# A change to a kernel

A Trainium2 kernel in raw Bass. Each change is traced through the code before it is run; then its result is given, and at the end why.

## The inputs

From the reference program:

~~~python
kernel_name = 'mk_perceiver_d1_seqx_r2_679ff5'
~~~

The reference program's inputs, by name, type and shape:

~~~text
x: float32 [16, 64, 512]
ctx_1024: float32 [16, 1601, 512]
L0_xattn_w_q: float32 [512, 512]
L0_xattn_w_kv: float32 [512, 64]
L0_xattn_w_concat: float32 [512, 512]
L0_attn_W_in: float32 [2112, 512]
L0_attn_dw_weight: float32 [1024, 4]
L0_attn_dw_bias: float32 [1024]
L0_attn_W_bc: float32 [4096, 1024]
L0_attn_W_out: float32 [512, 1024]
L0_attn_skip: float32 [1024]
L0_attn_A_log: float32 [32, 32]
L0_attn_dt_bias: float32 [32]
L0_ffn_prototypes: float32 [32, 512]
L0_ffn_B: float32 [32, 16, 512]
L0_ffn_A: float32 [32, 512, 16]
L0_ffn_bias: float32 [32, 512]
L0_ffn_temp: float32 []
~~~

## The kernel

This version passes the check below. Parts that the changes do not touch are left out, as marked.

~~~python
import numpy as np
import concourse.bass as bass
from concourse import mybir
from contextlib import ExitStack
F32 = mybir.dt.float32
F16 = mybir.dt.float16
U32 = mybir.dt.uint32
ALU = mybir.AluOpType
ACT = mybir.ActivationFunctionType
AX = mybir.AxisListType
P = 128
B, T, D = 16, 64, 512
TOK = B * T
NKEY = 1601
H, DH = 16, 32
DC = D // P
KT = -(-NKEY // P)
BLK = [(0, 401)] + [(401 + 400 * i, 400) for i in range(3)]
KB = 401
DI, SH, SN = 1024, 32, 32
VC = DI // P
NG = 8
HT = TOK // 2
HB = B // 2
PG = 4
NPASS = NG // PG
NS = PG * HB
TH = T // 2
HC = TH * HB
SUB = 2 * NPASS
CHUNK = T // PG
NP, RK = 32, 16
XS, WS = 16.0, 256.0
UNS = 1.0 / (XS * WS)
MS = 256.0
SC = 1.0 / (XS * XS * DH ** 0.5)
EPS = 1e-5
CH = D * D // P
HCHUNKS = 2 + 2 * NG + 2 + 2
NCHUNK = 4 + HCHUNKS
SEQ = [0, 1] + 2 * list(range(2, 2 + HCHUNKS)) + [2 + HCHUNKS, 3 + HCHUNKS]
FIRST, PIECES = 4, 2 * NCHUNK
UNITS = 16
ITEMS = UNITS + 1
EARLY = 2
UNITS_AT = (2, 1, 1, 1, 1, 2, 2, 1, 1, 2, 0, 0, 0)
KV_AT, Q_AT, V_AT, TURN_AT = (0, 5), 9, 12, 10
XG = ((0, 2), (2, 4), (4, 8))
QG = [(0, 1, 0, 4), (1, 1, 0, 4), (2, 2, 0, 2), (2, 2, 2, 2)] + [(t0, 2, m, 1) for t0 in (4, 6) for m in range(4)]
PVB, SIDE = 2, 3
QBANK = (2, 4)
CONST_AT = (11, 10)
VBANK = ((0, 1, 4, 5), (4, 5))
DS, AS = 4096.0, 16.0
LOG1P = [(-1.0) ** (k + 1) / k for k in range(1, 9)]
def wait(eng, sem, n):
    if isinstance(n, int) and n <= 0:
        return
    eng.wait_ge(sem, n)
def build(nc, x_in, ctx_in, w_in, wkv_in, wp_in, proto_in, protot_in, bias_in, conv_in, dwb_in, skip_in, alog_in,
          dtb_in, temp_in, out):
    es = ExitStack()
    with es:
        def sb(name, shape, dt=F32):
            return es.enter_context(nc.sbuf_tensor(name, shape, dt))
        def sem(name):
            return es.enter_context(nc.semaphore(name))
# ... lines 68 to 95 left out
        arena = sb("arena", [P, words])
        cursor = [0]
        def carve(n, dt=F32):
            a = cursor[0]
            cursor[0] += n
            assert cursor[0] <= words, cursor
            v = arena[:, a:a + n]
            return v if dt == F32 else v.bitcast(dt)
# ... lines 104 to 126 left out
        vh = carve(VC * HT // 2, F16).rearrange("p (v t) -> p v t", v=VC)
# ... lines 128 to 152 left out
        xn_b = t2
        gtmp = bt
        prod = kk[0:64, 0:HT + HB]
        prod_inv = d[0:64, 0, :]
# ... lines 157 to 184 left out
        ps = es.enter_context(nc.psum_tensor("ps", [P, 8, 512], F32))
        rows16 = nc.dram_tensor("norm_rows", (P, HT), F32, kind="Internal").ap()
        x16 = nc.dram_tensor("xn_half", (2, P, DC * HT), F16, kind="Internal").ap()
        w16 = nc.dram_tensor("w16", (NCHUNK, 2, P, CH), F16, kind="Internal").ap()
# ... lines 189 to 223 left out
        s_det, s_dinv = sem("determinant"), sem("inverse_determinant")
        s_bt, s_k, s_kk, s_yp, s_yv = sem("b_ready"), sem("kernel_products"), sem("kernel_masked"), sem("y_products"), sem("y_ready")
        s_ct = sem("c_ready")
        s_kh, s_ye = sem("kernels_of_two_heads"), sem("y_of_even_batches")
        s_gp, s_gs, s_gy, s_ghi, s_glo = sem("gate_products"), sem("gate_silu"), sem("gated"), sem("gated_hi"), sem("gated_lo")
        s_oq, s_op, s_xo = sem("out_first_half"), sem("out_products"), sem("x2")
        s_xx, s_pb = sem("x_squares"), sem("p2_broadcast")
# ... lines 231 to 236 left out
        LN = {4: (xn_c, (4, 5)), 5: (xn_c, (0, 1))}
        def cat_bank(t):
            return t % 2
        def one_batch(a, b):
            return a.rearrange("p (t b) -> p b t", b=HB)[:, b, :]
        def later_spread(hf, g):
            u = SUB * hf + 2 + g // 2
            return u if g % 2 == 1 and u < 2 * SUB else None
        def units_before(kt):
            return EARLY + sum(UNITS_AT[:kt])
        def q_group(b):
            return max(i for i, (t0, _, _, _) in enumerate(QG) if t0 <= b // 2)
        def q_bank(i):
            return QBANK[i] if i < 2 else SIDE
        def kv_bank(b, p):
            return 6 if (b, p) == (0, 1) else SIDE
# ... lines 253 to 257 left out
        def chunk_at(half, n):
            return 2 + half * HCHUNKS + n
# ... lines 260 to 272 left out
        def last_group(s):
            half, n = divmod(s - 2, HCHUNKS)
            if s >= 2 and half < 2 and 2 <= n < 2 + 2 * NG and n % 2 == 1:
                return NG * half + (n - 2) // 2
        def weights_there(pe, s):
            if s < 2:
                pe.wait_ge(s_wlo, 2)
            else:
                pe.wait_ge(s_w16[s % 2], 32 * (s // 2))
        def split3(pairs):
            (ah, al), (bh, bl) = pairs
            return [(ah, bh), (ah, bl), (al, bh)]
        @block.sync
        def _(sp):
            def weight_piece(q):
                if q >= 4:
                    sp.wait_ge(s_wlo, q - 3)
                elif q >= 2:
                    sp.wait_ge(s_wql, q - 1)
                sp.dma_start(wst[:, q % 2, :], w_in[q // 2, :, (q % 2) * (CH // 2):(q % 2 + 1) * (CH // 2)]
                             ).then_inc(s_wld[q % 2], 16)
            def load_x(g):
                for t in range(*XG[g]):
                    sp.dma_start(x[:, t, :], x_in[t]).then_inc(s_x[g], 16)
            def split_out(q):
                c, r = divmod(q, 2)
                cols = slice(r * (CH // 2), (r + 1) * (CH // 2))
                sp.wait_ge(s_wlo, q - 1)
                sp.dma_start(w16[c, 0, :, cols], wh[:, 0, cols]).then_inc(s_wout[r], 16)
                sp.dma_start(w16[c, 1, :, cols], wl[:, 0, cols]).then_inc(s_wout[r], 16)
# ... lines 303 to 312 left out
            def split_some(n):
                for q in range(*n):
                    split_out(q)
                    if q + 2 < PIECES:
                        weight_piece(q + 2)
# ... lines 318 to 326 left out
            for n in range(2, len(SEQ)):
# ... lines 328 to 331 left out
                G = last_group(n - 2)
# ... lines 333 to 348 left out
        def _(pool):
            n = [0]
            def link(ins):
                n[0] += 1
                ins.then_inc(s_pool, 1)
                pool.wait_ge(s_pool, n[0])
# ... lines 355 to 395 left out
            for v in range(VC):
                pool.wait_ge(s_vhi, v + 1)
                wait(pool, s_vlo, v - 1)
                link(nc.gpsimd.tensor_scalar(t2[:, v % 2, :], val[:, v, :], XS, 0.0, ALU.mult, ALU.add))
                nc.gpsimd.tensor_tensor(vl[:, v, :], t2[:, v % 2, :], vh[:, v, :], ALU.subtract).then_inc(s_vlo, 1)
            pool.wait_ge(s_xst, 32)
            pool.wait_ge(s_gp, 8)
# ... lines 403 to 405 left out
        def _(pe):
            mm = nc.tensor.matmul
            def bank(b):
                return ps[:, b, :]
            def layer_norm(k):
                var, stdd, xnr, tr, hi, lo = ln_sems[k]
                xn, banks = LN[k]
                for i in range(4):
                    pe.wait_ge(xnr, i + 1)
                    wait(pe, hi, i - 1)
                    wait(pe, lo, i - 1)
                    for c in range(DC):
                        last = nc.tensor.transpose(bank(banks[i % 2])[:, c * P:(c + 1) * P],
                                                   xn[:, i % 2, c * P:(c + 1) * P], ident[:, :])
                    last.then_inc(tr, 1)
            pe.wait_ge(s_const, 4)
            def x_turn(i):
                pe.wait_ge(s_xn, i + 1)
                wait(pe, s_xlo, i - 1)
                for c in range(DC):
                    last = nc.tensor.transpose(bank(i % 2)[:, c * P:(c + 1) * P], xn_a[:, i % 2, c * P:(c + 1) * P], ident[:, :])
                last.then_inc(s_xt, 1)
# ... lines 428 to 454 left out
            def v_turn(b):
                pe.wait_ge(s_side, use_no["vt", b])
                pe.wait_ge(s_khi, 4 * (b + 1))
                for kt in range(KT):
                    nk = min(P, NKEY - kt * P)
                    last = nc.tensor.transpose(ps[0:nk, SIDE, 32 * kt:32 * kt + 32], vt[96:128, kt * P:kt * P + nk],
                                               ident[96:128, 96:128])
                last.then_inc(s_vt, 1)
            def unit_banks(b, n):
                wait(pe, s_itemfree, ITEMS * b + n - 1)
                return 4 + 2 * ((ITEMS * b + n) % 2)
# ... lines 466 to 479 left out
            def turn_max(b):
                o = unit_banks(b, UNITS)
                pe.wait_ge(s_mx, b + 1)
                nc.tensor.transpose(ps[0:8, o, 0:P], mx, ident[:, :]).then_inc(s_item, 1)
            def s2(b, kt, q):
                n = 2 * (KT * b + kt) + q
                nk = min(P, NKEY - kt * P)
                wait(pe, s_exp, n - 1)
                if kt == 0 and q == 0:
                    pe.wait_ge(s_itemfree, ITEMS * (b + 1))
                mm(ps[0:nk, n % 2, :], ks[b % 3][0:104, kt * P:kt * P + nk],
                   qs[0:104, b * 1024 + q * 512:b * 1024 + q * 512 + 512], start=True, stop=True).then_inc(s_s2, 1)
            def pv(b, kt):
# ... lines 493 to 499 left out
                for h, a in enumerate((vv[b % 3][0:nk, kt, :], ones[0:nk, 0:DH])):
                    for j in range(4):
                        last = mm(ps[32 * j:32 * j + 32, PVB, 256 * h:256 * h + 256].rearrange("p (c t) -> p c t", c=DC), a,
                                  pr[k % 2][0:nk, :].rearrange("p (c j t) -> p c j t", c=DC, j=4)[:, :, j, :],
                                  start=(kt == 0 and h == 0), stop=(kt == KT - 1 and h == 1))
                last.then_inc(s_pv, 1)
            def cat(t):
# ... lines 507 to 518 left out
            def turn(t):
                half, i = divmod(t, 4)
                pe.wait_ge(ln_sems[2][2], t + 1)
                if half and i == 0:
                    pe.wait_ge(ln_sems[2][4], 4)
                    pe.wait_ge(ln_sems[2][5], 4)
                for c in range(DC):
                    last = mm(bank(4 + c).rearrange("p (t b) -> p b t", b=HB)[:, 2 * i:2 * i + 2, :], xn_b[:, t % 2, c * P:(c + 1) * P],
                              ident[:, :], start=True, stop=True)
                last.then_inc(ln_sems[2][3], 1)
# ... lines 529 to 553 left out
            for b in range(B):
                for kt in range(KT):
                    nb, nkt = (b, kt + 1) if kt + 1 < KT else (b + 1, 0)
                    n = units_before(kt)
                    if nb < B:
                        s2(nb, nkt, 0)
                    if b + 1 < B and UNITS_AT[kt] > 0:
                        s1(b + 1, n)
                    if b + 2 < B and kt >= KT - EARLY:
                        s1(b + 2, kt - (KT - EARLY))
                    if nb < B:
                        s2(nb, nkt, 1)
                    if b + 2 < B:
                        if kt in KV_AT:
                            kv(b + 2, KV_AT.index(kt))
                        if kt == Q_AT and b + 2 < len(QG):
                            q_products(b + 2)
                        if kt == V_AT:
# ... lines 572 to 591 left out
            def params(hf):
                pe.wait_ge(ln_sems[2 + hf][4], 4)
                pe.wait_ge(ln_sems[2 + hf][5], 4)
                pe.wait_ge(s_cact, 2)
                pe.wait_ge(s_cdve, 3)
                xh, xl = ((xbh, xbl), (early_h, early_l))[hf]
                k = 0
                for a, b in ((wph, xh), (wph, xl), (wpl, xh)):
                    for c in range(DC):
                        last = mm(ps[64 * hf:64 * hf + 64, 3, :], a[:, c, :], b[:, c, :], start=(k == 0), stop=(k == 3 * DC - 1))
                        k += 1
                last.then_inc(s_pp, 1)
            def spread(u, m):
                wait(pe, s_bcc, 4 * u + m - 1)
                gp, j = divmod(m, 2)
                hf, p, th = u // SUB, u // 2 % NPASS, u % 2
                for k in range(2):
                    c0 = (PG * p + 2 * gp + k) * P
                    last = mm(ps[:, 6 + m % 2, HC * k:HC * (k + 1)], (sel_1, sel_a)[j][0:96, c0:c0 + P],
                              pd[0:96, hf, j, HC * th:HC * (th + 1)], start=True, stop=True)
                last.then_inc(s_bc, 1)
            def value(hf, v):
                if v == 0:
# ... lines 615 to 617 left out
                    else:
                        pe.wait_ge(s_yv, NG)
                        pe.wait_ge(s_lg, NG)
                        pe.wait_ge(s_xld, 32)
                if hf == 0 and v in (0, 1):
                    pe.wait_ge(s_x1, 7 + v)
                if hf == 0 and v == 2:
                    pe.wait_ge(ln_sems[3][4], 4)
                    pe.wait_ge(ln_sems[3][5], 4)
                wait(pe, s_cv, 8 * hf + v - len(VBANK[hf]) + 1)
                wide(hf, 0, v, bank(VBANK[hf][v % len(VBANK[hf])]), s_vp)
            def dt_turn():
                pe.wait_ge(s_pdr, 1)
                pe.wait_ge(s_pvfree, B)
                for b in range(HB):
                    bp, e = divmod(b, 2)
                    last = mm(ps[T * e:T * e + T, 2, 64 * bp:64 * bp + 64], one_batch(cp[0:64, 1, :], b),
                              ident[0:64, 0:64], start=True, stop=True)
                last.then_inc(s_dt, 1)
# ... lines 637 to 658 left out
            for hf in range(2):
# ... lines 660 to 664 left out
                def bc(g, j):
                    G = NG * hf + g
# ... lines 667 to 675 left out
                    k = 0
                    for a, b in ((hi, vh), (hi, vl), (lo, vh)):
                        for c in range(VC):
                            last = mm(bank(j), a[:, c, j % 2, :], b[:, c, :], start=(k == 0), stop=(k == 3 * VC - 1))
                            k += 1
                    last.then_inc(s_bp, 1)
                def ss(g):
                    G = NG * hf + g
                    pe.wait_ge(s_sq, 4 * G + 4)
                    wait(pe, s_lg, G)
                    for j in range(4):
                        last = mm(ps[32 * j:32 * j + 32, 4, :], head_of[:, 28 - 4 * g:60 - 4 * g], rn[:, j, :], start=True, stop=True)
                    last.then_inc(s_ss, 1)
                def values(g):
                    G = NG * hf + g
                    wait(pe, s_kk, G - 1)
                    pe.wait_ge(s_bcc, 8)
                    for b in range(HB):
                        bp, e = divmod(b, 2)
                        last = mm(ps[T * e:T * e + T, 6, bp * P:(bp + 1) * P], one_batch(val[:, g, :], b), ident[:, :],
                                  start=True, stop=True)
                    last.then_inc(s_ut, 1)
                def kernels(g):
                    G = NG * hf + g
# ... lines 700 to 717 left out
                def outputs(g):
                    G = NG * hf + g
                    pe.wait_ge(s_kk, G + 1)
                    pe.wait_ge(s_utd, G + 1)
                    wait(pe, s_yv, G)
                    for e in range(2):
                        if e:
                            pe.wait_ge(s_ye, G + 1)
                        for bp in range(4):
                            for h in range(4):
                                t0 = (2 * bp + e) * T
                                col = (h % 2) * 512 + (h // 2) * 256 + bp * T
                                last = mm(ps[32 * h:32 * h + 32, 5, t0:t0 + T],
                                          ut[g % 2][T * e:T * e + T, bp, 32 * h:32 * h + 32],
                                          kk[T * e:T * e + T, col:col + T],
                                          start=True, stop=True)
                        if e == 0:
                            last.then_inc(s_ye, 1)
                    last.then_inc(s_yp, 1)
                for g in range(NG):
                    u = later_spread(hf, g)
                    first = hf == 0 and g == 1
                    bc(g, 0)
                    if first:
# ... lines 742 to 753 left out
                    if u is not None:
                        for m in range(2, 4):
                            spread(u, m)
                    if not first:
                        bc(g, 2)
                        bc(g, 3)
                    ss(g)
                    if u is not None:
                        pe.wait_ge(s_bcc, 4 * u + 4)
                    if g:
                        pe.wait_ge(s_utc, NG * hf + g + 1)
                        kernels(g - 1)
                for v in range(VC):
                    if v == 1:
                        outputs(NG - 2)
                    if v < 4:
                        wait(pe, s_raw, 4 * NG * (hf + 1) - 3 + v)
                    elif v == 4:
                        pe.wait_ge(s_lg, NG * (hf + 1))
                    elif v == 5:
                        pe.wait_ge(s_yv, NG * hf + NG - 1)
                    else:
                        pe.wait_ge(s_gs, 8 * hf + v - 5)
                    wide(hf, 2 + 2 * NG, v, bank(v % 6), s_gp)
                    if v == 5:
                        kernels(NG - 1)
                    if v == 7:
                        pe.wait_ge(s_gs, 8 * hf + 6)
                        outputs(NG - 1)
                for q in range(2):
                    s = chunk_at(hf, 4 + 2 * NG + q)
                    weights_there(pe, s)
                    hi = wh[:, s % 2, :].rearrange("p (k n) -> p k n", k=4)
                    lo = wl[:, s % 2, :].rearrange("p (k n) -> p k n", k=4)
                    pe.wait_ge(s_ghi, 8 * hf + 4 * q + 4)
                    pe.wait_ge(s_glo, 8 * hf + 4 * q + 4)
                    if q == 0:
                        wait(pe, s_gs, 8 * (hf + 1))
                    for t in range(4):
                        if hf == 1 and q == 1 and t == 2:
                            pe.wait_ge(s_yv, 2 * NG)
                            pe.wait_ge(s_lg, 2 * NG)
                            layer_norm(4)
                        k = 0
                        for a, b in ((vh, hi), (vh, lo), (vl, hi)):
                            for c in range(4):
                                last = mm(bank(t), a[:, 4 * q + c, t * P:(t + 1) * P], b[:, c, :],
                                          start=(q == 0 and k == 0), stop=(q == 1 and k == 11))
                                k += 1
                        last.then_inc((s_oq, s_op)[q], 1)
            pe.wait_ge(s_xo, 8)
            layer_norm(5)
            pe.wait_ge(s_pb, 1)
            mm(ps[:, 6, 0:NP], ones[0:NP, :], p2d[0:NP, :], start=True, stop=True).then_inc(s_pb, 1)
            for k in (4, 5):
                pe.wait_ge(ln_sems[k][4], 4)
                pe.wait_ge(ln_sems[k][5], 4)
            for t in range(8):
                k = 0
                for a, b in ((xch, pth), (xch, ptl), (xcl, pth)):
                    for c in range(DC):
                        last = mm(ps[:, 7, t * NP:(t + 1) * NP], a[:, c, t * P:(t + 1) * P], b[:, c, :],
                                  start=(k == 0), stop=(k == 3 * DC - 1))
                        k += 1
            last.then_inc(s_xp, 1)
            sB, sA = len(SEQ) - 2, len(SEQ) - 1
            Wb = wh[:, sB % 2, :].rearrange("p (c n) -> p c n", c=DC), wl[:, sB % 2, :].rearrange("p (c n) -> p c n", c=DC)
            Wa = wh[:, sA % 2, :].rearrange("p (c n) -> p c n", c=DC), wl[:, sA % 2, :].rearrange("p (c n) -> p c n", c=DC)
            def h_tile(t):
                wait(pe, s_hw, t - 1)
                k = 0
                for a, b in ((xch, Wb[0]), (xch, Wb[1]), (xcl, Wb[0])):
                    for c in range(DC):
                        last = mm(bank(t % 2), a[:, c, t * P:(t + 1) * P], b[:, c, :], start=(k == 0), stop=(k == 3 * DC - 1))
                        k += 1
                last.then_inc(s_hp, 1)
# ... lines 830 to 862 left out
        def _(act):
            n = [0]
            f = nc.scalar.activation
            def link(ins):
                n[0] += 1
                ins.then_inc(s_act, 1)
                act.wait_ge(s_act, n[0])
            def layer_norm(k, hi_t, t0=0):
                var, stdd, xnr, tr, hi, lo = ln_sems[k]
                xn, banks = LN[k]
                tt = slice(4 * (k % 2), 4 * (k % 2) + 4)
                act.wait_ge(var, 1)
                f(std[:, tt], rstd[:, tt], ACT.Sqrt).then_inc(stdd, 1)
                for i in range(4):
                    act.wait_ge(tr, i + 1)
                    src = ps[:, banks[i % 2], :].rearrange("p (c t) -> p c t", c=DC)
                    wait(act, s_xx, t0 + i)
                    f(xsq, xn[:, i % 2, :], ACT.Square, accum_out=x2[:, t0 + i:t0 + i + 1]).then_inc(s_xx, 1)
                    f(hi_t[:, :, (t0 + i) * P:(t0 + i + 1) * P], src, ACT.Copy, scale=XS).then_inc(hi, 1)
            for dst, src in ((wp[:, :, :], wp_in), (alog[:, :], alog_in), (dtb[0:32, :], dtb_in), (dtb[64:96, :], dtb_in), (conv_w[:, :, :], conv_in),
                             (conv_b[:, :], dwb_in), (skip[:, :], skip_in)):
# ... lines 884 to 886 left out
            def x_root(g):
                act.wait_ge(s_var, g + 1)
                f(std[:, slice(*XG[g])], rstd[:, slice(*XG[g])], ACT.Sqrt).then_inc(s_std, 1)
            def x_normal(i):
                act.wait_ge(s_rs, 1 + (i > 1) + (i > 3))
                wait(act, s_xt, i - 1)
                f(xn_a[:, i % 2, :], x[:, i, :], ACT.Identity, scale=rstd[:, i:i + 1], bias=nmr[:, i:i + 1]).then_inc(s_xn, 1)
            def x_hi(i):
                act.wait_ge(s_xt, i + 1)
                f(xah[:, :, i * P:(i + 1) * P], ps[:, i % 2, :].rearrange("p (c t) -> p c t", c=DC), ACT.Copy,
                  scale=XS).then_inc(s_xhi, 1)
            def wq_hi(r):
                act.wait_ge(s_wld[r], 16)
                f(wqh[:, 2 * r:2 * r + 2, :], wst[:, r, :].rearrange("p (c n) -> p c n", c=2), ACT.Copy, scale=WS).then_inc(s_wqh, 1)
            def q_hi(i, j0, j1):
                t0, nt, m0, nm = QG[i]
                act.wait_ge(s_q, i + 1)
                for j in range(j0, j1):
                    dst = qs[0:32, :].rearrange("p (b m j t) -> p j m b t", b=B, m=4, j=4)[:, j, m0:m0 + nm, 2 * t0:2 * (t0 + nt), :]
                    last = f(dst, ps[32 * j:32 * j + 32, q_bank(i), 0:nm * nt * P].rearrange("p (m b t) -> p m b t", m=nm, b=2 * nt), ACT.Copy,
                             scale=1.0 / WS)
                if j1 == 4:
                    last.then_inc(s_qhi, 1)
# ... lines 910 to 925 left out
            def kv(b, p, r):
                if p == 0 and r == 0:
                    wait(act, s_s2, 2 * KT * (b - 2))
                    wait(act, s_vt, b)
                if r == 0:
                    act.wait_ge(s_kvp, 2 * b + p + 1)
                k0, w = BLK[2 * p + r]
                f(ks[b % 3][0:32, k0:k0 + w], ps[64 * r:64 * r + 32, kv_bank(b, p), 0:w], ACT.Copy, scale=XS)
                f(vt[96:128, k0:k0 + w], ps[64 * r + 32:64 * r + 64, kv_bank(b, p), 0:w], ACT.Copy).then_inc(s_khi, 1)
            def probs(b, kt):
                k = KT * b + kt
                nk = min(P, NKEY - kt * P)
                wait(act, s_pv, k - 1)
                for q in range(2):
                    n = 2 * k + q
                    act.wait_ge(s_s2, n + 1)
                    f(pr[k % 2][0:nk, 512 * q:512 * q + 512], ps[0:nk, n % 2, :], ACT.Exp, scale=SC).then_inc(s_exp, 1)
            def attn_hi(b):
                act.wait_ge(s_pvfree, b + 1)
                f(oth[:, :, b * T:(b + 1) * T], on[b % 2], ACT.Copy, scale=XS).then_inc(s_oh, 1)
            def scale_row(t):
                act.wait_ge(ln_sems[2][0], t + 1)
                link(f(std[:, t:t + 1], rstd[:, t:t + 1], ACT.Ln))
                f(rstd[:, t:t + 1], std[:, t:t + 1], ACT.Exp, scale=-0.5).then_inc(ln_sems[2][1], 1)
            def x_half(half, c):
                act.wait_ge(ln_sems[2][3], 4 * half + 4)
                f((xbh, early_h)[half][:, c, :], ps[:, 4 + c, :], ACT.Copy, scale=XS).then_inc(ln_sems[2 + half][4], 1)
            for p in range(2):
                for r in range(2):
# ... lines 955 to 957 left out
            f(amat[:, :], alog[:, :], ACT.Exp).then_inc(s_cact, 1)
            f(wph[:, :, :], wp[:, :, :], ACT.Copy, scale=WS).then_inc(s_cact, 1)
            f(pth[:, :, :], proto_t[:, :, :], ACT.Copy, scale=WS).then_inc(s_cact, 1)
            for i in range(4, 8):
                x_normal(i)
# ... lines 963 to 966 left out
            for b in range(B):
                for kt in range(KT):
                    probs(b, kt)
                    if b + 2 < B:
                        for p in range(2):
                            if kt in (KV_AT[p] + 1, KV_AT[p] + 2):
                                kv(b + 2, p, kt - KV_AT[p] - 1)
                        if b + 2 < len(QG) and kt == Q_AT + 1:
                            q_hi(b + 2, 0, 4)
                    if kt == 3 and b:
                        attn_hi(b - 1)
            attn_hi(B - 1)
            def params(hf):
                act.wait_ge(s_pp, hf + 1)
                act.wait_ge(s_y, 8)
                rows, o = slice(32 * hf, 32 * hf + 32), 64 * hf
                f(cp[rows, 0, :], ps[o:o + 32, 3, :], ACT.Exp, bias=dtb[o:o + 32, 0:1], scale=UNS).then_inc(s_pe1, 1)
                k = cp[rows, 3, :]
                link(f(k, ps[o + 32:o + 64, 3, :], ACT.Exp, scale=-UNS))
                link(f(k, k, ACT.Ln, bias=1.0))
                f(k, k, ACT.Exp, scale=-1.0).then_inc(s_pe1, 1)
            def spread(u, m):
                gp, j = divmod(m, 2)
                if m == 0 and u > 1:
                    act.wait_ge(s_rec, 2 * TH * u)
                act.wait_ge(s_bc, 4 * u + m + 1)
                dst = (coef if u else coef0)[:, j, :, :].rearrange("p t (g b) -> p g t b", b=HB)[:, 2 * gp:2 * gp + 2]
                f(dst, ps[:, 6 + m % 2, :].rearrange("p (g t b) -> p g t b", g=2, b=HB), ACT.Copy,
                  scale=(-1.0 / DS, 1.0 / (DS * AS))[j]).then_inc(s_bcc, 1)
            def last_tap(hf, v):
                n = len(VBANK[hf])
                act.wait_ge(s_vp, 8 * hf + v + 1)
                wait(act, s_silu, 8 * hf + v - n + 1)
                f(raw[:, v % n, :], ps[:, VBANK[hf][v % n], :], ACT.Copy, scale=conv_w[:, v, 3:4]).then_inc(s_cm, 1)
            def silu(hf, v):
                act.wait_ge(s_cv, 8 * hf + v + 1)
                f(val[:, v, :], raw[:, v % len(VBANK[hf]), :], ACT.Silu, bias=conv_b[:, v:v + 1], scale=UNS).then_inc(s_silu, 1)
                act.wait_ge(s_silu, 8 * hf + v + 1)
                f(vh[:, v, :], val[:, v, :], ACT.Copy, scale=XS).then_inc(s_vhi, 1)
            for t in range(5):
                scale_row(t)
# ... lines 1008 to 1024 left out
            for e in range(2):
                own = slice(32 * e, 32 * e + 32)
                f(growth[0:32, e, :], prod[own, 0:HT], ACT.Copy)
                last = f(growth[64:96, e, :], prod_inv[own, :], ACT.Copy)
            last.then_inc(s_grow, 1)
            act.wait_ge(s_dt, 1)
            f(dtt, ps[:, 2, 0:256].rearrange("p (b h) -> p b h", b=4), ACT.Copy, scale=-1.0).then_inc(s_dtc, 1)
            for m in range(4):
                spread(0, m)
# ... lines 1034 to 1039 left out
            for hf in range(2):
# ... lines 1041 to 1047 left out
                nc.scalar.preload_act_table_set("natural_log_exp_and_others")
                for g in range(NG):
                    G = NG * hf + g
                    u = later_spread(hf, g)
                    def norm():
                        act.wait_ge(s_ss, G + 1)
                        wait(act, s_rn, 64 * G)
                        f(rc, ps[:, 4, :], ACT.Ln, bias=tiny[:, 0:1]).then_inc(s_lg, 1)
                        act.wait_ge(s_lg, G + 1)
                        link(f(rc, rc, ACT.Exp, scale=0.5))
                        link(f(rc, rc, ACT.Ln, bias=tiny[:, 1:2]))
                        f(rc, rc, ACT.Exp, scale=-1.0).then_inc(s_rc, 1)
                    act.wait_ge(s_ut, G + 1)
                    wait(act, s_yp, G - 1)
                    f(ut[g % 2], ps[:, 6, :].rearrange("p (b i) -> p b i", b=4), ACT.Copy).then_inc(s_utc, 1)
                    if u is not None:
                        spread(u, 0)
                        spread(u, 1)
                    for j in range(4):
                        N = 4 * G + j
                        act.wait_ge(s_bp, N + 1)
                        wait(act, s_normed, G)
                        f(rn[:, j, :], ps[:, j, :], ACT.Square, scale=UNS).then_inc(s_sq, 1)
                        if j == 0 and u is not None:
                            for m in range(2, 4):
                                spread(u, m)
                        if j < 2:
                            wait(act, s_bt, G)
                        else:
                            wait(act, s_craw, G)
                        f(raw[:, j, :], ps[:, j, :], ACT.Copy, scale=UNS).then_inc(s_raw, 1)
                    norm()
                    act.wait_ge(s_det, G + 1)
                    link(f(d[:, 1, :], d[:, 1, :], ACT.Ln))
                    link(f(d[:, 1, :], d[:, 1, :], ACT.Exp, scale=-1.0))
                    f(d[:, 0, :], d[:, 1, :], ACT.Copy, scale=-1.0).then_inc(s_dinv, 1)
                for v in range(VC):
                    act.wait_ge(s_gp, 8 * hf + v + 1)
                    wait(act, s_bt, 8 * hf + 8)
                    wait(act, s_ct, 8 * hf + 8)
                    f(gate[:, v, :], ps[:, v % 6, :], ACT.Silu, scale=UNS).then_inc(s_gs, 1)
                for v in range(VC):
                    act.wait_ge(s_gy, 8 * hf + v + 1)
                    f(vh[:, v, :], gtmp[:, v % 2, :], ACT.Copy, scale=XS).then_inc(s_ghi, 1)
            layer_norm(4, xch)
            layer_norm(5, xch, 4)
            act.wait_ge(s_xx, 8)
            act.wait_ge(s_late, 32)
            f(xsq[0:NP, :], proto, ACT.Square, accum_out=p2[:, :]).then_inc(s_cact, 1)
            act.wait_ge(s_d2, 1)
            f(ds, fa, ACT.Sqrt).then_inc(s_sqd, 1)
            act.wait_ge(s_dif, 1)
            f(ew, ds, ACT.Exp, scale=nit[:, 3:4]).then_inc(s_e, 1)
            for q in range(2):
                act.wait_ge(s_wtt, q + 1)
                f(wt[0:NP, 4 * q:4 * q + 4, :], ps[0:NP, 6, :].rearrange("p (t n) -> p t n", t=4), ACT.Copy,
                  scale=XS * WS).then_inc(s_wt, 1)
            for t in range(8):
                act.wait_ge(s_ht, t + 1)
                wait(act, s_fp, t - 1)
                f(hh[:, t % 2, :, :], ps[:, 4 + t % 2, :].rearrange("p (c n) -> p c n", c=DC), ACT.Copy,
                  scale=XS).then_inc(s_hhi, 1)
        @block.vector
        def _(dve):
            n = [0]
            V = nc.vector
            def link(ins):
                n[0] += 1
                ins.then_inc(s_dve, 1)
                dve.wait_ge(s_dve, n[0])
            def moments(k, ready):
                tiles = range(4 * (k % 2), 4 * (k % 2) + 4)
                for i in tiles:
                    ready(i)
                    link(V.bn_stats(stats[:, i, :], x[:, i, :]))
                    link(V.bn_aggr(mv[:, i, :], stats[:, i, :]))
                V.tensor_scalar(rstd[:, tiles[0]:tiles[0] + 4], mv[:, tiles[0]:tiles[0] + 4, 1], EPS, None,
                                ALU.add).then_inc(ln_sems[k][0], 1)
            def normalise(k, hi_t, lo_t, t0=0):
                var, stdd, xnr, tr, hi, lo = ln_sems[k]
# ... lines 1128 to 1131 left out
                def normed(i):
                    wait(dve, tr, i - 1)
                    wait(dve, s_xx, t0 + i - 1)
                    V.tensor_scalar(xn[:, i % 2, :], x[:, x0 + i, :], mv[:, x0 + i, 0:1], rstd[:, x0 + i:x0 + i + 1],
                                    ALU.subtract, ALU.mult).then_inc(xnr, 1)
                normed(0)
                for i in range(4):
# ... lines 1139 to 1143 left out
                    cols = slice((t0 + i) * P, (t0 + i + 1) * P)
                    V.scalar_tensor_tensor(lo_t[:, :, cols], src, XS, hi_t[:, :, cols], ALU.mult,
                                           ALU.subtract).then_inc(lo, 1)
            def attn_residual(t):
                dve.wait_ge(s_y, t + 1)
                V.scalar_tensor_tensor(x[:, t, :], ps[:, cat_bank(t), :], UNS, x[:, t, :], ALU.mult, ALU.add).then_inc(s_x1, 1)
                dve.wait_ge(s_x1, t + 1)
                link(V.bn_stats(stats[:, t, :], x[:, t, :]))
                link(V.bn_aggr(mv[:, t, :], stats[:, t, :]))
                V.tensor_scalar(rstd[:, t:t + 1], mv[:, t:t + 1, 1], EPS, None, ALU.add).then_inc(ln_sems[2][0], 1)
            def attn_normal(t):
                dve.wait_ge(ln_sems[2][1], t + 1)
                wait(dve, ln_sems[2][3], t - 1)
                V.tensor_scalar(xn_b[:, t % 2, :], x[:, t, :], mv[:, t, 0:1], rstd[:, t:t + 1], ALU.subtract,
                                ALU.mult).then_inc(ln_sems[2][2], 1)
            def x_half(half, c):
                dve.wait_ge(ln_sems[2 + half][4], c + 1)
                V.scalar_tensor_tensor((xbl, early_l)[half][:, c, :], ps[:, 4 + c, :], XS, (xbh, early_h)[half][:, c, :],
                                       ALU.mult, ALU.subtract).then_inc(ln_sems[2 + half][5], 1)
            link(V.memset(tiny[:, 0:1], 1e-19))
# ... lines 1164 to 1169 left out
            def x_moments(g):
                dve.wait_ge(s_x[g], 16 * (XG[g][1] - XG[g][0]))
                for i in range(*XG[g]):
                    link(V.bn_stats(stats[:, i, :], x[:, i, :]))
                    link(V.bn_aggr(mv[:, i, :], stats[:, i, :]))
                t = slice(*XG[g])
                V.tensor_scalar(rstd[:, t], mv[:, t, 1], EPS, None, ALU.add).then_inc(s_var, 1)
            def x_scales(g):
                t = slice(*XG[g])
                dve.wait_ge(s_std, g + 1)
                link(V.reciprocal(rstd[:, t], std[:, t]))
                V.scalar_tensor_tensor(nmr[:, t], mv[:, t, 0], -1.0, rstd[:, t], ALU.mult, ALU.mult).then_inc(s_rs, 1)
            def x_lo(i):
                dve.wait_ge(s_xhi, i + 1)
                cols = slice(i * P, (i + 1) * P)
                V.scalar_tensor_tensor(xal[:, :, cols], ps[:, i % 2, :].rearrange("p (c t) -> p c t", c=DC), XS, xah[:, :, cols],
                                       ALU.mult, ALU.subtract).then_inc(s_xlo, 1)
            def wq_lo(r):
                dve.wait_ge(s_wqh, r + 1)
                V.scalar_tensor_tensor(wql[:, 2 * r:2 * r + 2, :], wst[:, r, :].rearrange("p (c n) -> p c n", c=2), WS,
                                       wqh[:, 2 * r:2 * r + 2, :], ALU.mult, ALU.subtract).then_inc(s_wql, 1)
# ... lines 1191 to 1204 left out
            def attn_lo(b):
                dve.wait_ge(s_oh, b + 1)
                cols = slice(b * T, (b + 1) * T)
                V.scalar_tensor_tensor(otl[:, :, cols], on[b % 2], XS, oth[:, :, cols], ALU.mult, ALU.subtract).then_inc(s_ol, 1)
            def k_lo(b, p):
                for r in range(2):
                    k0, w = BLK[2 * p + r]
                    dve.wait_ge(s_khi, 4 * b + 2 * p + r + 1)
                    last = V.scalar_tensor_tensor(ks[b % 3][32:64, k0:k0 + w], ps[64 * r:64 * r + 32, kv_bank(b, p), 0:w], XS,
                                                  ks[b % 3][0:32, k0:k0 + w], ALU.mult, ALU.subtract)
                if kv_bank(b, p) == SIDE:
                    last.then_inc(s_side, 1)
                cols = slice(BLK[2 * p][0], k0 + w)
                V.tensor_copy(ks[b % 3][64:96, cols], ks[b % 3][0:32, cols]).then_inc(s_kc, 1)
            def v_copy(b):
                dve.wait_ge(s_vt, b + 1)
                wait(dve, s_pv, KT * (b - 2))
                vp = ps[:, SIDE, 0:KT * 32].rearrange("p (k n) -> p k n", k=KT)
                nk = NKEY - (KT - 1) * P
                V.tensor_copy(vv[b % 3][0:nk, KT - 1, :], vp[0:nk, KT - 1, :]).then_inc(s_vv, 1)
                V.tensor_copy(vv[b % 3][:, 0:KT - 1, :], vp[:, 0:KT - 1, :]).then_inc(s_side, 1)
            def unit_max(b, n):
                dve.wait_ge(s_item, ITEMS * b + n + 1)
                o = 4 + 2 * ((ITEMS * b + n) % 2)
                V.tensor_reduce(mxp[:, n // 2, n % 2:n % 2 + 1], ps[:, o:o + 2, 0:KB], AX.XY, ALU.max).then_inc(s_itemfree, 1)
            def row_max(b):
                dve.wait_ge(s_itemfree, ITEMS * b + UNITS)
                V.tensor_reduce(mx, mxp, AX.X, ALU.max, negate=True).then_inc(s_mx, 1)
            def shift(b):
                dve.wait_ge(s_item, ITEMS * (b + 1))
                o = 4 + 2 * ((ITEMS * b + UNITS) % 2)
                V.tensor_tensor(qs[96:104, b * 1024:(b + 1) * 1024].rearrange("p (i n) -> p i n", i=8),
                                ps[0:8, o, 0:P].unsqueeze(1).to_broadcast([8, 8, P]), eye8[:, :, :],
                                ALU.mult).then_inc(s_itemfree, 1)
            def finish(b):
                dve.wait_ge(s_pv, KT * (b + 1))
                o = ps[:, PVB, :].rearrange("p (k c t) -> p k c t", k=2, c=DC)
                V.reciprocal(rl, o[:, 1]).then_inc(s_rl, 1)
                dve.wait_ge(s_rl, b + 1)
                V.tensor_tensor(on[b % 2], o[:, 0], rl, ALU.mult).then_inc(s_pvfree, 1)
# ... lines 1245 to 1299 left out
            for b in range(B):
                if b:
                    finish(b - 1)
                for kt in range(KT):
# ... lines 1304 to 1309 left out
                    if b + 2 < B:
                        for p in range(2):
                            if kt == KV_AT[p] + 3:
                                k_lo(b + 2, p)
                        if kt == Q_AT + 2 and b + 2 < len(QG):
                            q_lo(b + 2)
                        if kt == V_AT:
                            v_copy(b + 2)
                        if kt >= KT - EARLY:
                            unit_max(b + 2, kt - (KT - EARLY))
                    if b and kt == 4:
                        attn_lo(b - 1)
                    if 0 <= b - CONST_AT[0] < 5 and kt == CONST_AT[1]:
                        constants(b - CONST_AT[0])
            finish(B - 1)
# ... lines 1325 to 1372 left out
            def start(p):
                w = psi[p]
                for j, r, first in ((0, 0, 0.0), (0, 1, 1.0), (1, 0, -1.0), (1, 1, 0.0)):
                    last = V.memset(w[:, j, 0, r * NS:(r + 1) * NS], first)
                link(last)
            def recur(u, t0, n):
                w = psi[u // 2 % NPASS]
                dve.wait_ge(s_bcc, 4 * u + 4)
                for k in range(t0, t0 + n):
                    t, r = TH * (u % 2) + k, 2 * (TH * u + k)
                    V.tensor_tensor(rm.rearrange("p j (r s) -> p j r s", r=2), w[:, :, t, :].rearrange("p j (r s) -> p j r s", r=2),
                                    (coef if u else coef0)[:, :, k, :].unsqueeze(2).to_broadcast([P, 2, 2, NS]), ALU.mult).then_inc(s_rec, 1)
                    dve.wait_ge(s_rec, r + 1)
                    V.tensor_tensor(w[:, :, t + 1, :], w[:, :, t, :], rm[:, ::-1, :], ALU.add).then_inc(s_rec, 1)
                    dve.wait_ge(s_rec, r + 2)
            def conv(hf, v):
                n = len(VBANK[hf])
                dve.wait_ge(s_cm, 8 * hf + v + 1)
                o, src = raw[:, v % n, :], ps[:, VBANK[hf][v % n], :]
                for k in (2, 1, 0):
                    s = (3 - k) * HB
                    ins = V.scalar_tensor_tensor(o[:, s:HT], src[:, 0:HT - s], conv_w[:, v, k:k + 1], o[:, s:HT],
                                                 ALU.mult, ALU.add)
                    if k:
                        link(ins)
                    else:
                        ins.then_inc(s_cv, 1)
            def split_value(hf, v):
                dve.wait_ge(s_vhi, 8 * hf + v + 1)
                V.scalar_tensor_tensor(vl[:, v, :], val[:, v, :], XS, vh[:, v, :], ALU.mult, ALU.subtract).then_inc(s_vlo, 1)
            def scaled(hf, g):
                G = NG * hf + g
                dve.wait_ge(s_rc, G + 1)
                dve.wait_ge(s_grow, 1)
                V.tensor_tensor(rc, rc, growth[:, hf, :], ALU.mult).then_inc(s_rcs, 1)
# ... lines 1408 to 1417 left out
            for hf in range(2):
                def split_gated(v):
                    dve.wait_ge(s_ghi, 8 * hf + v + 1)
                    V.scalar_tensor_tensor(vl[:, v, :], gtmp[:, v % 2, :], XS, vh[:, v, :], ALU.mult, ALU.subtract).then_inc(s_glo, 1)
                if hf:
                    for v in range(VC):
# ... lines 1424 to 1427 left out
                def chunk(g, first=0, n=CHUNK):
                    at = CHUNK * (g % PG)
                    u = SUB * hf + 2 * (g // PG + 1) + at // TH
                    if u < 2 * SUB:
                        if at == 0:
                            start(u // 2 % NPASS)
                        recur(u, at % TH + first, n)
                def masked(g):
                    G = NG * hf + g
                    dve.wait_ge(s_k, G + 1)
                    wait(dve, s_yp, G)
                    V.tensor_tensor(kk.rearrange("p (n t) -> p n t", t=T),
                                    ps[:, 6:8, :].rearrange("p a (n t) -> p (a n) t", t=T),
                                    causal[:, :].unsqueeze(1).to_broadcast([P, 16, T]), ALU.mult).then_inc(s_kk, 1)
                def outputs(g):
                    G = NG * hf + g
                    dve.wait_ge(s_yp, G + 1)
                    o = val[:, g, :].rearrange("p (t b) -> p t b", b=HB)
                    V.scalar_tensor_tensor(o, o, skip[:, g:g + 1], ps[:, 5, :].rearrange("p (b t) -> p t b", b=HB), ALU.mult,
                                           ALU.add).then_inc(s_yv, 1)
                def state(g):
                    w = psi[g // PG]
                    t = slice(0, T), slice(1, T + 1)
                    def part(j, k):
                        return w[:, j, t[k], :].rearrange("p t (r g b) -> p r t g b", r=2, b=HB)[:, :, :, g % PG, :]
                    return part(0, 1), part(1, 1), part(1, 0)
                def rows(a):
                    return a.rearrange("p (t b) -> p t b", b=HB).unsqueeze(1).to_broadcast([P, 2, T, HB])
                def by_time(a):
                    return a.rearrange("p j (t b) -> p j t b", b=HB)
                def determinant(g):
                    q1, p1, _ = state(g)
                    d4 = by_time(d)
                    wait(dve, s_dinv, NG * hf + g)
                    V.tensor_tensor(d4[:, 0], p1[:, 0], q1[:, 1], ALU.mult)
                    link(V.tensor_tensor(d4[:, 1], p1[:, 1], q1[:, 0], ALU.mult))
                    V.tensor_tensor(d[:, 1, :], d[:, 1, :], d[:, 0, :], ALU.subtract).then_inc(s_det, 1)
                def vectors(g):
                    G = NG * hf + g
# ... lines 1467 to 1469 left out
                    hs = slice(32 * hf + 4 * g, 32 * hf + 4 * g + 4)
                    V.tensor_tensor(u4, u4, dtt[:, :, hs].unsqueeze(3).to_broadcast([P, 4, 4, 32]), ALU.mult).then_inc(s_utd, 1)
                    dve.wait_ge(s_rn, 64 * (G + 1))
                    V.tensor_tensor(raw, raw, rn, ALU.mult).then_inc(s_normed, 1)
                    dve.wait_ge(s_normed, G + 1)
                    wait(dve, s_k, G)
                    V.tensor_tensor(by_time(bt), p0, rows(raw[:, 0, :]), ALU.mult)
                    link(V.tensor_tensor(by_time(t2), q1, rows(raw[:, 1, :]), ALU.mult))
                    V.tensor_tensor(bt, bt, t2, ALU.add).then_inc(s_bt, 1)
                    dve.wait_ge(s_bt, G + 1)
                    V.tensor_tensor(by_time(ct), q1, rows(raw[:, 2, :]), ALU.mult)
                    V.tensor_tensor(by_time(t2), p1, rows(raw[:, 3, :]), ALU.mult).then_inc(s_craw, 1)
                    dve.wait_ge(s_craw, G + 1)
                    link(V.tensor_tensor(ct, ct, t2, ALU.subtract))
                    dve.wait_ge(s_dinv, G + 1)
                    V.tensor_tensor(ct, ct, d, ALU.mult).then_inc(s_ct, 1)
                    dve.wait_ge(s_ct, G + 1)
                determinant(0)
                if hf:
                    scaled(hf, 0)
                for g in range(NG):
                    if g == NG - 1:
                        outputs(g - 1)
                    vectors(g)
                    if g < NG - 1:
                        chunk(g)
                    else:
                        chunk(g, 0, CHUNK // 2)
                    if g + 1 < NG:
                        scaled(hf, g + 1)
                    masked(g)
                    if g + 1 < NG:
                        determinant(g + 1)
                    if 0 < g < NG - 1:
                        outputs(g - 1)
                for v in range(VC):
                    if v == 2:
                        outputs(NG - 1)
                    dve.wait_ge(s_gs, 8 * hf + v + 1)
                    if v >= 2:
                        dve.wait_ge(s_ghi, 8 * hf + v - 1)
                        dve.wait_ge(s_glo, 8 * hf + v - 1)
                    V.tensor_tensor(gtmp[:, v % 2, :].rearrange("p (b t) -> p t b", b=HB),
                                    val[:, v, :].rearrange("p (t b) -> p t b", b=HB),
                                    gate[:, v, :].rearrange("p (t b) -> p t b", b=HB), ALU.mult).then_inc(s_gy, 1)
                    if v:
                        split_gated(v - 1)
                split_gated(VC - 1)
                chunk(NG - 1, CHUNK // 2, CHUNK // 2)
                def residual(t):
                    dve.wait_ge(s_op, t + 1)
                    V.scalar_tensor_tensor(x[:, t, :], ps[:, t % 4, :], UNS, x[:, t, :], ALU.mult, ALU.add).then_inc(s_xo, 1)
                if hf == 0:
                    for t in range(4):
                        residual(t)
                else:
                    def residual_there(t):
                        residual(t)
                        dve.wait_ge(s_xo, t + 1)
                    moments(4, lambda i: dve.wait_ge(s_xo, i + 1))
                    normalise(4, xch, xcl)
                    moments(5, residual_there)
                    normalise(5, xch, xcl, 4)
            dve.wait_ge(s_xx, 8)
            dve.wait_ge(s_cact, 4)
            V.tensor_scalar(p2d[0:NP, :], ident[0:NP, 0:NP], p2[:, 0:1], None, ALU.mult).then_inc(s_pb, 1)
            dve.wait_ge(s_pb, 2)
            V.tensor_copy(p2b, ps[:, 6, 0:NP]).then_inc(s_pb, 1)
            dve.wait_ge(s_pb, 3)
            sh3 = [P, 8, NP]
            link(V.tensor_tensor(fa, p2b.unsqueeze(1).to_broadcast(sh3), x2.unsqueeze(2).to_broadcast(sh3), ALU.add))
            dve.wait_ge(s_xp, 1)
            link(V.scalar_tensor_tensor(fa, ps[:, 7, 0:8 * NP].rearrange("p (t n) -> p t n", t=8), -2.0 * UNS, fa,
                                        ALU.mult, ALU.add))
            V.tensor_scalar(fa, fa, 0.0, None, ALU.max).then_inc(s_d2, 1)
# ... lines 1545 to 1567 left out
            def weighted(t):
                dve.wait_ge(s_hp, t + 1)
                wait(dve, s_ht, t - 1)
                V.scalar_tensor_tensor(hw[:, t % 2, :].rearrange("p (n r) -> p n r", n=NP),
                                       ps[:, t % 2, :].rearrange("p (n r) -> p n r", n=NP), UNS,
                                       wn[:, t, :].unsqueeze(2).to_broadcast([P, NP, RK]), ALU.mult,
                                       ALU.mult).then_inc(s_hw, 1)
            weighted(0)
            for t in range(8):
# ... lines 1577 to 1579 left out
                wait(dve, s_fp, t - 1)
                V.scalar_tensor_tensor(hl[:, t % 2, :, :], ps[:, 4 + t % 2, :].rearrange("p (c n) -> p c n", c=DC), XS,
                                       hh[:, t % 2, :, :], ALU.mult, ALU.subtract).then_inc(s_hlo, 1)
                dve.wait_ge(s_fp, t + 1)
                V.scalar_tensor_tensor(x[:, t, :], ps[:, 2 + t % 2, :], UNS, x[:, t, :], ALU.mult, ALU.add).then_inc(s_fo, 1)
def kernel(x, ctx_1024, L0_xattn_w_q, L0_xattn_w_kv, L0_xattn_w_concat, L0_attn_W_in, L0_attn_dw_weight, L0_attn_dw_bias,
# ... lines 1586 to 1590 left out
    def lay(v, split, order, shape):
        return np.ascontiguousarray(a(v).reshape(split).transpose(order).reshape(shape))
# ... lines 1593 to 1620 left out
    args = [nc.dram_tensor("in_" + k, v.shape, mybir.dt.from_np(v.dtype), kind="ExternalInput").ap() for k, v in arrays.items()]
    out = nc.dram_tensor("out_x", (8, P, D), F32, kind="ExternalOutput").ap()
# ... lines 1623 to 1626 left out
~~~

## The check

Each version is built for the chip and then run in the instruction-level simulator with its race detector on. The run must end, and the outputs must be finite and agree with the reference within bounds. A version can fail by a data race, a semaphore race, a deadlock, NaN or inf, wrong values, a read of memory that it has not written, or a refusal by the build. The simulator fills memory that was never written with NaN and refuses most reads of bytes that still belong to an earlier tile.

## Change 1, to the kernel above

~~~diff
--- before.py
+++ after.py
@@ -787,9 +787,9 @@
                     lo = wl[:, s % 2, :].rearrange("p (k n) -> p k n", k=4)
                     pe.wait_ge(s_ghi, 8 * hf + 4 * q + 4)
                     pe.wait_ge(s_glo, 8 * hf + 4 * q + 4)
-                    if q == 0:
-                        wait(pe, s_gs, 8 * (hf + 1))
-                    for t in range(4):
+                    for t in ((2, 3, 0, 1), range(4))[q]:
+                        if q == 0 and t == 0:
+                            pe.wait_ge(s_gs, 8 * (hf + 1))
                         if hf == 1 and q == 1 and t == 2:
                             pe.wait_ge(s_yv, 2 * NG)
                             pe.wait_ge(s_lg, 2 * NG)
@@ -1081,14 +1081,18 @@
                     link(f(d[:, 1, :], d[:, 1, :], ACT.Ln))
                     link(f(d[:, 1, :], d[:, 1, :], ACT.Exp, scale=-1.0))
                     f(d[:, 0, :], d[:, 1, :], ACT.Copy, scale=-1.0).then_inc(s_dinv, 1)
+                def gated_hi(v):
+                    act.wait_ge(s_gy, 8 * hf + v + 1)
+                    f(vh[:, v, :], gtmp[:, v % 2, :], ACT.Copy, scale=XS).then_inc(s_ghi, 1)
                 for v in range(VC):
                     act.wait_ge(s_gp, 8 * hf + v + 1)
                     wait(act, s_bt, 8 * hf + 8)
                     wait(act, s_ct, 8 * hf + 8)
                     f(gate[:, v, :], ps[:, v % 6, :], ACT.Silu, scale=UNS).then_inc(s_gs, 1)
-                for v in range(VC):
-                    act.wait_ge(s_gy, 8 * hf + v + 1)
-                    f(vh[:, v, :], gtmp[:, v % 2, :], ACT.Copy, scale=XS).then_inc(s_ghi, 1)
+                    if v >= 2:
+                        gated_hi(v - 2)
+                for v in range(VC - 2, VC):
+                    gated_hi(v)
             layer_norm(4, xch)
             layer_norm(5, xch, 4)
             act.wait_ge(s_xx, 8)
@@ -1503,8 +1507,9 @@
                     if 0 < g < NG - 1:
                         outputs(g - 1)
                 for v in range(VC):
-                    if v == 2:
+                    if v == VC - 1:
                         outputs(NG - 1)
+                        dve.wait_ge(s_yv, NG * (hf + 1))
                     dve.wait_ge(s_gs, 8 * hf + v + 1)
                     if v >= 2:
                         dve.wait_ge(s_ghi, 8 * hf + v - 1)
~~~

### Trace

1. Hunks in diff order.
 - PE, out-projection: at `q == 0` the tiles go 2, 3, 0, 1. The wait on `s_gs` for 8*(hf+1) moves from before the loop to just before tile 0. Touched: banks 0 to 3, `s_oq`, `s_gs`.
 - ACT: `gated_hi(v)` is the old `vh` copy. It now runs after silu v+2 instead of after all eight. Touched: `vh`, `gtmp`, `s_gy`, `s_ghi`, `s_gs`.
 - DVE: `outputs(NG - 1)` moves from v = 2 to v = 7 and gains a wait on `s_yv` for NG*(hf+1). Touched: bank 5, `val[:, 7, :]`, `s_yp`, `s_yv`.

2. PE order, banks. The gate products use `bank(v % 6)`: v = 0..7 go to banks 0,1,2,3,4,5,0,1. Can tile 2 overwrite bank 2 before silu 2 has read it? After v = 7 PE executes `pe.wait_ge(s_gs, 8 * hf + 6)` before `outputs(NG - 1)`. With hf = 0 that is 6, so silus 0 to 5 are complete, including those reading banks 2 and 3. Tiles 2 and 3 are safe with no new wait. Banks 0 and 1 are last read by silus 6 and 7, counts 7 and 8. Tile 0 waits for 8 and tile 1 follows it on the same queue. For hf = 1 the numbers are 14 and 16, and the relation is the same.

3. Accumulation. `start` is `q == 0 and k == 0`, so each bank's first matmul still clears its own bank's bits. The four groups are in four different banks, and the Trainium skill's PSUM page limits a clear to the 2 KiB bank written. The second half, `q == 1`, runs 0,1,2,3 and adds to its own bank. `s_op` is still raised in the order t = 0..3, as `residual(t)` expects with `s_op >= t+1`. `s_oq` still receives four increments per half. Its reader is in left-out lines; only a reader wanting a particular tile rather than all four would notice, and no printed line is such a reader.

4. ACT against the earlier `vh` readers. `bc` reads `vh` and `vl` for all heads. Is `vh[:, 0, :]` overwritten early? `gated_hi(0)` follows silu 2, which waited for `s_gp >= 8*hf+3`. On PE that product comes after every `bc` of g = 7, and the TensorE page states that matmuls complete in program order. The reads are finished. `vl[:, 0, :]` is written by `split_gated(0)` after `s_ghi`, which is later still. `wide` is partly left out, so its operands are not fully visible. However, value products through the same helper run while `silu(hf, v)` refills `vh`, which does not suggest that it reads `vh`.

5. Can ACT wait in a circle at `gated_hi(0)`? It has issued silus 0, 1 and 2 and waits for `s_gy >= 8*hf+1`. DVE gives that after `masked(7)`, which needs `s_k` from `kernels(7)` on PE, placed after the product v = 5. Products v = 0..3 wait for `s_raw`, v = 4 for `s_lg`, and v = 5 for `s_yv >= 8*hf+7`. The last comes from DVE's `outputs(6)` at g = 7, fed by PE's `outputs(NG - 2)` at v = 1. None needs a further silu. The waits inside `kernels` are left out; its target, banks 6 and 7, is not read by a silu. `chunk(7, 0, ...)` for hf = 0 uses u = 5, and its spreads are issued by ACT at g = 7, before the silus. DVE reaches v = 0 and needs `s_gs` 1, already present.

6. Hand run, hf = 0.
 - DVE v = 0: `s_gs` 1, gives gy 1. ACT finishes `gated_hi(0)`, giving ghi 1.
 - DVE v = 1: `s_gs` 2, gy 2, then `split_gated(0)` needs ghi 1 and gives glo 1.
 - PE v = 6 needs gs 1 and v = 7 needs gs 2, both present, so gp reaches 8.
 - ACT v = 3: gs 4, then `gated_hi(1)` needs gy 2, giving ghi 2.
 - DVE v = 4: gs 5, ghi 3, glo 3. Gy 3 enables ghi 3 after silu 4. `split_gated(2)` at DVE v = 3 consumes ghi 3 and gives glo 3. All are present, so gy 5 follows.
 - DVE v = 6: gs 7, ghi 5 (`gated_hi(4)`, after silu 6), glo 5; gy 7. Then `split_gated(5)` needs ghi 6, from `gated_hi(5)` after silu 7. That silu needs gp 8, already there, and `gated_hi(5)` needs gy 6, given.
 - DVE v = 7: `outputs(7)` needs yp 8.

7. Is yp 8 reachable at that point? PE's `outputs(NG - 1)` needs gs 6, kk 8, utd 8 and yv 7. Gs 6 was raised at ACT v = 5, whose predecessor `gated_hi(2)` needs gy 3, given at DVE v = 2. None of these needs DVE's v = 7. So yp 8 arrives, yv becomes 8, and the new wait 8*(hf+1) = 8 is met by that instruction alone. Then ghi 6 and glo 6 are present and gy 8 follows. ACT's tail gives ghi 7 and 8, and DVE consumes them in `split_gated(6)` and `split_gated(7)`. PE's `q == 0` needs ghi 4 and glo 4, and `q == 1` needs 8 of each. For hf = 1 all targets shift by eight.

8. `gtmp` slots. gy(v) rewrites slot v % 2 after ghi v-1 and glo v-1, that is, after `gated_hi(v-2)` and `split_gated(v-2)`. `gtmp` is also `bt`, read by PE in `kernels(7)`. `masked(7)` has waited for `s_k` before v = 0, so that read is over.

9. `val` read-after-write on DVE. The VectorE page warns that a same-engine read needs a semaphore. `val[:, 6, :]` comes from `outputs(6)`. gy(6) waits for gs 7, which follows gp 7, and PE waited for yv 7 before product 5; so it is ordered. Slices 0 to 5 are covered because PE's `outputs(6)` waited for yv 6 and DVE then waited for its yp. `val[:, 7, :]` is now written immediately before gy(7) reads it, and `dve.wait_ge(s_yv, NG * (hf + 1))` stands between them.

10. Bank 5 is now read later. Its next writers are `value(1, v)`, behind `pe.wait_ge(s_yv, NG)`, and `layer_norm(4)`, behind `pe.wait_ge(s_yv, 2 * NG)`. Between them the out-projection touches banks 0 to 3 only. The late read does not share a bank with it.

11. Ends of the halves. ACT leaves each half only after `gated_hi(7)`, so after gy 8, before refilling `val` or `vh`. `gate[:, v, :]` slices are distinct, and the silus are only later than before. No operand changed engine, dtype or shape.

12. Weighing. No cycle, lost order or changed value appears in the printed lines. What remains unseen is `kernels`, `wide` and the reader of `s_oq`. The riskiest new access is PE writing banks 2 and 3 before all the silus are done, closed by `pe.wait_ge(s_gs, 8 * hf + 6)`; the moved `outputs(7)` is closed by the new `s_yv` wait. The forecast is a pass.

Verdict before the run: it passes the check (chance of passing: 91 in 100).

### Result

The version passed the check. It also gave the right result on a Trainium2 chip.

## Why change 1 passed

A near version failed with a data race:

~~~text
RaceCondition: Single-core race (core 0)
READ(arena) without proper synchronization with prior op WRITE(arena) which is DVE instruction #1215, but this READ is only synchronized with DVE instructions through #1214.
[cut]
~~~

From that version to this one:

~~~diff
--- before.py
+++ after.py
@@ -1510,4 +1510,5 @@
                     if v == VC - 1:
                         outputs(NG - 1)
+                        dve.wait_ge(s_yv, NG * (hf + 1))
                     dve.wait_ge(s_gs, 8 * hf + v + 1)
                     if v >= 2:
~~~

The place most easily broken is the moved `outputs(NG - 1)`. It writes `val[:, 7, :]`, and the gating `tensor_tensor` at v = 7 reads that slice as DVE's next compute instruction. Three waits already stood between them. `s_gs` at 8*hf+8 comes from ACT, and nothing printed makes that silu follow this write. `s_ghi` and `s_glo` at 8*hf+6 are met by the copy and split of slice 5, and `split_gated(5)` was issued just before `outputs(NG - 1)`. None proves the new write complete.

`dve.wait_ge(s_yv, NG * (hf + 1))` does: the write itself raises `s_yv` to 8, or 16 in the second half. The near version lacks only this line. Its message says a READ of `arena` is synchronised with DVE through #1214 while the write is #1215. Likely #1214 is `split_gated(5)`, covered by the `s_glo` wait, and #1215 is the write in `outputs(NG - 1)`; the message does not name the lines.

At its old place, v = 2, the write stood before later DVE work, and the v = 7 waits on `s_ghi` and `s_glo` at 8*hf+6 cover that work. The rule comes from the VectorE skill page, and the message agrees: queue order and the DRAIN do not make a same-engine read-after-write safe. Whether the near version reads stale data on a chip is not run.

The trace in hindsight. Step 9 decided it: it found `val[:, 7, :]` "written immediately before gy(7) reads it" and closed that on the added `s_yv` wait. Step 12 ranked the reuse of banks 2 and 3 as riskiest and put this pair second, though the near version failed on a read of `arena`. Step 4 rested partly on a guess about what `wide` reads, step 5 on the unseen waits in `kernels`, and step 3 on an unseen reader of `s_oq`; the passing run settles these for the simulator, and the correct chip result shows no harm there.

To carry over. When a DVE write is moved to just before a DVE instruction that reads the same bytes, check that some wait between them can be met only after that write completes; waits on other engines or on earlier DVE instructions may stop one instruction short.
